# A change to a kernel

A Trainium2 kernel in raw Bass. Each change is traced through the code before it is run; then its result is given, and at the end why.

## The inputs

From the reference program:

~~~python
kernel_name = 'mk_adj_preln_d1_adj_r2_b8da49'
_drawn_inputs = setup_inputs
def setup_inputs(seed: int=0):
    np.random.seed(seed)
    _w = jnp.asarray
    def _rec_inputs():
        import jax
        import jax.numpy as jnp
        _gk = jax.random.key(seed)
        x = 7.22e-05 + 1 * jax.random.normal(jax.random.fold_in(_gk, 1), (32, 256, 1024), jnp.float32)
        _w = (1.0 + jnp.arange(256, dtype=jnp.float32)) ** (-0.5)
        _w = _w / _w.mean()
        _pij = jnp.clip(0.0078125 * _w[:, None] * _w[None, :], 0.0, 1.0)
        _a = jax.random.uniform(jax.random.fold_in(_gk, 2), (256, 256)) < _pij
        _a = jnp.logical_or(_a, jnp.swapaxes(_a, -1, -2))
        _a = jnp.logical_or(_a, jnp.eye(256, dtype=bool))
        _af = _a.astype(jnp.float32)
        _af = _af * jax.random.uniform(jax.random.fold_in(_gk, 3), (256, 256), jnp.float32, 0.05, 0.0885215)
        adj = _af
        return (x, adj)
    x, adj = _rec_inputs()
    def _L0_gnn_setup():
        import jax, jax.numpy as jnp
        import numpy as np
        B, S, N = (8, 256, 1024)
        HID = 256
        K = 8
        def _construct_adj(x, k):
            Bn, Sn, Nn = x.shape
            fv = x.mean(axis=1)
            nf = fv / jnp.linalg.norm(fv, axis=1, keepdims=True)
            sim = nf[:, :, None] * nf[:, None, :]
            kk = min(k, Nn - 1)
            _, idx = jax.lax.top_k(sim, kk + 1)
            idx = idx[..., 1:]
            b_ix = jnp.arange(Bn)[:, None, None]
            r_ix = jnp.arange(Nn)[None, :, None]
            adj = jnp.zeros((Bn, Nn, Nn), x.dtype).at[b_ix, r_ix, idx].set(1.0)
            adj = jnp.maximum(adj, jnp.swapaxes(adj, 1, 2))
            d = jnp.arange(Nn)
            adj = adj.at[:, d, d].set(1.0)
            return adj
        def _gc(x, adj, W, b):
            deg = adj.sum(axis=2, keepdims=True)
            deg = jnp.where(deg == 0, jnp.ones_like(deg), deg)
            h = x @ W.T + b
            return jnp.einsum('bij,bjh->bih', adj / deg, h)
        key = jax.random.key(seed)
        k0, k1, k2 = jax.random.split(key, 3)
        x = jax.random.normal(k0, (B, S, N), jnp.float32)
        W1 = jax.random.normal(k1, (HID, S), jnp.float32) * 0.02
        b1 = jnp.zeros((HID,), jnp.float32)
        W2 = jax.random.normal(k2, (S, HID), jnp.float32) * 0.02
        b2 = jnp.zeros((S,), jnp.float32)
        return {'x': x, 'W1': W1, 'b1': b1, 'W2': W2, 'b2': b2}
    _L0_gnn_all = _L0_gnn_setup()
    _L0_gnn_in = {k: v for k, v in _L0_gnn_all.items() if k in ('b1', 'b2')}
    del _L0_gnn_all
    return {'x': x, 'adj': adj, 'L0_gnn_b1': _L0_gnn_in['b1'], 'L0_gnn_b2': _L0_gnn_in['b2']}
def setup_inputs(seed=0):
    import zlib
    import numpy as np
    out = dict(_drawn_inputs(seed))
    spreads = {'L0_gnn_b1': (0.0, 0.555), 'L0_gnn_b2': (0.0, 0.1)}
    factors = {}
    for name, (base, spread) in spreads.items():
        noise = np.random.default_rng([zlib.crc32(name.encode()), seed]).standard_normal(out[name].shape)
        drawn = base * np.exp(spread * noise) if base else spread * noise
        out[name] = jnp.asarray(drawn.astype(out[name].dtype))
    for name, factor in factors.items():
        out[name] = (out[name] * factor).astype(out[name].dtype)
    return out
~~~

## The kernel

This version passes the check below. Parts that the changes do not touch are left out, as marked.

~~~python
import concourse.bass as bass
from concourse import mybir
from concourse.alu_op_type import AluOpType as ALU
from contextlib import ExitStack
ACT = mybir.ActivationFunctionType
AX = mybir.AxisListType
F32 = mybir.dt.float32
F32R = mybir.dt.float32r
BF16 = mybir.dt.bfloat16
B, S, N = 32, 256, 1024
P = 128
KC = S // P
HALF = 512
NH = N // HALF
GB = 2
NG = B // GB
RING = 3
CH = GB * KC
UNITS = GB * NH
TOPK = 8
NC = 8
ROWS = 32
R = GB * ROWS
PARTS = 2
NU = TOPK
U0 = 1
DEG = float(TOPK + 1)
EPS = 1e-5
BIG = 2.0 ** 100
PAD = 8
# ... lines 31 to 54 left out
MID = 10
LATE = 5
TK = 9
C_WANT, C_NEG, C_PICK = 0, 1, 2
C_BASE = C_PICK + 2 * GB * NC
C_CUT = C_BASE + 2 * GB * NC
C_ALL = C_CUT + P
def gnn_kernel(nc, x, adj_t, bias1, bias2, consts, out):
    x_v = x.rearrange("b (k p) n -> b p k n", p=P)
    out_v = out.rearrange("b (k p) n -> b p k n", p=P)
    t_rows = nc.dram_tensor("t_rows", (B, N), BF16, kind="Internal").ap()
    with ExitStack() as ctx:
        def sb(name, shape, dt=F32):
            return ctx.enter_context(nc.sbuf_tensor(name, shape, dt))
        def sem(name):
            return ctx.enter_context(nc.semaphore(name))
        xs = sb("xs", [P, RING, GB, KC, N])
        hi = sb("hi", [P, RING, GB, KC, N], F32R)
        lo = sb("lo", [P, RING, GB, KC, N], F32R)
        hf = sb("hf", [P, KC, N])
        y1 = sb("y1", [P, 2, KC, HALF])
        ob = sb("ob", [P, GB, KC, N])
        wt = sb("wt", [P, KC, S])
        wh = sb("wh", [P, KC, S], F32R)
        wl = sb("wl", [P, KC, S], F32R)
        cs = sb("cs", [P, C_ALL])
        b1 = sb("b1", [P, KC])
        b2 = sb("b2", [R, S])
        cut = sb("cut", [R, P], F32R)
        sums = sb("sums", [P, R], F32R)
        spare = sb("spare", [P, 8])
        ones = sb("ones", [R, P])
        fv = sb("fv", [R, N + PAD])
        top = sb("top", [R, 2, 8])
        code = sb("code", [R, N], BF16)
        tr = sb("tr", [R, N], BF16)
        onehot = sb("onehot", [R, RING, N], F32R)
        count = sb("count", [R, RING])
        count_r = sb("count_r", [R, RING, 2 * GB * NC])
        tmap = sb("tmap", [P, GB, N], BF16)
        junk = sb("junk", [P, 2, N], BF16)
# ... lines 96 to 113 left out
        pt = sb("pt", [P, 6, KC, GB])
        p2 = sb("p2", [P, RING, KC, GB, NC])
        acc = sb("acc", [P, RING, KC, GB, NH + 2])
        yu = sb("yu", [P, GB, KC, NU])
        snk = sb("snk", [P, 3, KC, GB])
        q2 = sb("q2", [P, KC, GB, ROWS])
        rx = sb("rx", [R, S])
        rh = sb("rh", [R, S], F32R)
        l2w = sb("l2w", [R, S], F32R)
        ps = [ctx.enter_context(nc.psum_tensor(f"ps{i}", [P, KC, HALF], F32)) for i in range(3)]
        pf = ctx.enter_context(nc.psum_tensor("pf", [P, N], F32))
        pf_n = pf[:, 0:2 * GB * NC]
        pf_q = pf[:, 64:64 + KC * GB * NC].rearrange("p (m c) -> p m c", m=KC)
        def bank_of(slot, unit):
            return (2 * UNITS * slot + unit) % 3
        def q2_bank(slot):
            return ps[bank_of(slot, UNITS + 2)][0:R, 0, 0:S]
        x_in = [[sem(f"x_in{s}{b}") for b in range(GB)] for s in range(RING)]
        loaded = sem("loaded")
        const_ready = sem("const_ready")
        b2_ready = sem("b2_ready")
        w_hi = sem("w_hi")
        w_ready = sem("w_ready")
# ... lines 137 to 146 left out
        fv_copied = sem("fv_copied")
# ... lines 148 to 158 left out
        bv_ready = sem("bv_ready")
# ... lines 160 to 162 left out
        l1_out = sem("l1_out")
# ... lines 164 to 169 left out
        l2w_step = sem("l2w_step")
        l2w_ready = sem("l2w_ready")
        l2_ps = sem("l2_ps")
        done = sem("done")
        stored = [sem(f"stored{b}") for b in range(GB)]
        def some(value):
            return not isinstance(value, int) or value > 0
        def hold(dve, s, value, column):
            dve.wait_ge(s, value)
            dve.memset(spare[:, column:column + 1], 0.0)
        def after(g, slot, lap, d):
            return g + d, (slot + d) % RING, lap + (slot + d) // RING
        def schedule(eng, body):
            body(-2, 1, -1, False, False, True)
            body(-1, 2, -1, False, True, True)
            body(0, 0, 0, True, True, True)
            laps = (NG - 3) // RING
            with eng.Fori(0, laps) as i:
                for j in range(RING):
                    g, slot = 3 * i + (1 + j), (1 + j) % RING
                    body(g, slot, i + (1 + j) // RING, True, True, True)
            for g in range(1 + RING * laps, NG):
                body(g, g % RING, g // RING, True, g + 1 < NG, g + 2 < NG)
        block = ctx.enter_context(nc.Block())
        @block.sync
        def _(sp):
            for dst, src in ((wt[:], adj_t.rearrange("(k p) o -> p k o", p=P)), (cs[:], consts),
                             (b1[:], bias1), (b2[:], bias2.to_broadcast([R, S]))):
                sp.dma_start(dst, src).then_inc(loaded, 16)
            def load(g, slot, b):
                sp.dma_start(xs[:, slot, b], x_v[g * GB + b]).then_inc(x_in[slot][b], 16)
            for g in range(RING):
                for b in range(GB):
                    load(g, g, b)
            def body(g, slot, lap, main, mid_, prep):
                def store(b):
                    sp.wait_ge(done, UNITS * g + NH * (b + 1))
                    sp.dma_start(out_v[g * GB + b], ob[:, b]).then_inc(stored[b], 16)
                if mid_:
                    q = g + 1
                    sp.wait_ge(t_ready, q + 1)
                    sp.dma_start(t_rows[bass.ds(q * GB, GB)], tr[0:R:ROWS, :]).then_inc(t_saved, 16)
                    sp.wait_ge(t_saved, 16 * (q + 1))
                    if some(GB * q):
                        sp.wait_ge(st_done, GB * q)
                    for b in range(GB):
                        sp.dma_start(tmap[:, b], t_rows[bass.ds(q * GB + b, 1)].to_broadcast([P, N])
                                     ).then_inc(t_spread, 16)
                if main:
                    for b in range(GB):
                        store(b)
                        if not isinstance(g, int) or g + RING < NG:
                            load(g + RING, slot, b)
            schedule(sp, body)
            for b in range(GB):
                sp.wait_ge(stored[b], 16 * NG)
        @block.tensor
        def _(pe):
            def product(dst, col, rows_hi, rows_lo, start, stop):
                for k in range(KC):
                    for w, r in ((wh, rows_hi), (wh, rows_lo), (wl, rows_hi)):
                        last = pe.matmul(dst, w[:, k, col * P:(col + 1) * P], r(k),
                                         start=(start and k == 0 and w is wh and r is rows_hi),
                                         stop=(stop and k == KC - 1 and w is wl))
                return last
            def unit_main(g, slot, b, half, bank, start_now=True):
                cols = slice(half * HALF, (half + 1) * HALF)
                for m in range(KC):
                    product(ps[bank][:, m], m, lambda k: hi[:, slot, b, k, cols],
                            lambda k: lo[:, slot, b, k, cols], True, False)
            def unit_rows(slot, b, half, bank, rows, signal):
                lanes = slice(b * ROWS, b * ROWS + PARTS * NC)
                for m in range(KC):
                    last = pe.matmul(ps[bank][:, m], rows(lanes, m),
                                     onehot[lanes, slot, half * HALF:(half + 1) * HALF],
                                     start=False, stop=True)
                last.then_inc(signal, 1)
            pe.wait_ge(const_ready, 4)
            pe.wait_ge(w_ready, 1)
            def body(g, slot, lap, main, mid_, prep):
                q, qs, ql = after(g, slot, lap, 1)
                p, pslot, plap = after(g, slot, lap, 2)
                def layer1(b, half):
                    u = b * NH + half
                    bank = bank_of(slot, u)
                    pe.wait_ge(lo_ready, CH * g + KC * (b + 1))
                    if u < 3:
                        if some(UNITS * g - UNITS + (u + 2)):
                            pe.wait_ge(done, UNITS * g - UNITS + (u + 2))
                    else:
                        pe.wait_ge(l1_out, UNITS * g + (u - 2))
                    if u == 0:
                        pe.wait_ge(class_ready, g + 1)
                    unit_main(g, slot, b, half, bank)
                    unit_rows(slot, b, half, bank, lambda lanes, m: cut[lanes, :], l1_ps)
                def layer2(u):
                    bank = bank_of(slot, UNITS + u)
                    if u < 3:
                        pe.wait_ge(l1_out, UNITS * g + (u + 2))
                    else:
                        pe.wait_ge(done, UNITS * g + (u - 2))
                    pe.wait_ge(lo2_ready, UNITS * g + u + 1)
                    unit_main(g, slot, u // NH, u % NH, bank)
                def layer2_rows(u):
                    bank = bank_of(slot, UNITS + u)
                    unit_rows(slot, u // NH, u % NH, bank,
                              lambda lanes, m: l2w[lanes, m * P:(m + 1) * P], l2_ps)
                def class_sizes():
                    if prep:
                        pe.wait_ge(fv_copied, GB * p + 1)
                    pe.wait_ge(count_ready, q + 1)
                    pe.matmul(pf_n, ones[:, :], count_r[:, qs], start=True, stop=True).then_inc(n_ready, 1)
                def times_q1():
                    pe.wait_ge(q1_ready, 3 * (q + 1))
                    for m in range(KC):
                        for k in range(KC):
                            last = pe.matmul(pf_q[:, m], wt[:, k, m * P:(m + 1) * P],
                                             q1[:, k].rearrange("p b c -> p (b c)"),
                                             start=(k == 0), stop=(k == KC - 1))
                    last.then_inc(wq1_ready, 1)
                def means(b):
                    if b == 0:
                        if some(g + 1):
                            pe.wait_ge(bv_ready, g + 1)
                        if some(GB * (g + 2)):
                            pe.wait_ge(fv_copied, GB * (g + 2))
                    elif mid_:
                        pe.wait_ge(bv_ready, q + 1)
                    else:
                        pe.wait_ge(fv_copied, GB * p + 1)
                    pe.wait_ge(lo_ready, CH * p + KC * (b + 1))
                    for half in range(NH):
                        cols = slice(half * HALF, (half + 1) * HALF)
                        for k in range(KC):
                            for part, t in enumerate((hi, lo)):
                                last = pe.matmul(pf[0:R, cols], sums[:], t[:, pslot, b, k, cols],
                                                 start=(k == 0 and part == 0),
                                                 stop=(k == KC - 1 and part == 1))
                    last.then_inc(fv_ready, 1)
                def times_q2():
                    pe.wait_ge(q2_ready, KC * (g + 1))
                    pe.wait_ge(l1_out, UNITS * (g + 1))
                    for k in range(KC):
                        last = pe.matmul(q2_bank(slot), q2[:, k].rearrange("p b c -> p (b c)"), wt[:, k],
                                         start=(k == 0), stop=(k == KC - 1))
                    last.then_inc(wq2_ready, 1)
                if main:
                    for u in range(UNITS):
                        layer1(u // NH, u % NH)
                    layer2(0)
                    layer2(1)
                    times_q2()
                if prep:
                    means(0)
                if main:
                    pe.wait_ge(l2w_ready, g + 1)
                    layer2_rows(0)
                    layer2_rows(1)
                    layer2(2)
                if mid_:
                    class_sizes()
                if main:
                    layer2_rows(2)
                    layer2(3)
                if mid_:
                    times_q1()
                if main:
                    layer2_rows(3)
                if prep:
                    means(1)
            schedule(pe, body)
        @block.scalar
        def _(act):
            act.wait_ge(loaded, 64)
            def body(g, slot, lap, main, mid_, prep):
                p, pslot, plap = after(g, slot, lap, 2)
                def root(b):
                    act.wait_ge(mv_ready, GB * p + b + 1)
                    act.activation(std[:, b], var[:, b], ACT.Sqrt).then_inc(std_ready, 1)
                def h_chunk(b, k):
                    if k == 0:
                        act.wait_ge(coef_ready, GB * p + b + 1)
                    if some(CH * p + KC * b + k - 1):
                        act.wait_ge(lo_ready, CH * p + KC * b + k - 1)
                    act.activation(hf[:, k], xs[:, pslot, b, k], ACT.Relu, bias=nbias[:, b, k:k + 1],
                                   scale=rstd[:, pslot, b, k:k + 1],
                                   accum_out=s_all[:, pslot, b, k:k + 1]).then_inc(h_ready, 1)
                def h_hi(b, k):
                    act.wait_ge(h_ready, CH * p + KC * b + k + 1)
                    if some(UNITS * (p - RING) + NH * (b + 1)):
                        act.wait_ge(l2_ps, UNITS * (p - RING) + NH * (b + 1))
                    act.activation(hi[:, pslot, b, k], hf[:, k], ACT.Copy).then_inc(hi_ready, 1)
                def means_copy(b):
                    act.wait_ge(fv_ready, GB * p + b + 1)
                    if b == 0 and some(p):
                        act.wait_ge(t_ready, p)
                    lanes = slice(b * ROWS, (b + 1) * ROWS)
                    act.activation(fv[lanes, 0:N], pf[lanes, :], ACT.Copy).then_inc(fv_copied, 1)
                def layer1_out(u):
                    b, half = u // NH, u % NH
                    bank = bank_of(slot, u)
                    if u == 0:
                        act.wait_ge(bv_ready, g + 1)
                    act.wait_ge(l1_ps, UNITS * g + u + 1)
                    if some(UNITS * g + u - 1):
                        act.wait_ge(lo2_ready, UNITS * g + u - 1)
                    bias = bv[:, slot, :, b]
                    first = U0 + NU if half == 0 else 0
                    for m in range(KC):
                        last = act.activation(y1[:, u % 2, m, first:], ps[bank][:, m, first:], ACT.Relu,
                                              bias=bias[:, m, 0:1], scale=1.0 / DEG,
                                              accum_out=acc[:, slot, m, b, half:half + 1])
                    if half == 0:
                        for m in range(KC):
                            act.activation(y1[:, u % 2, m, 0:U0], ps[bank][:, m, 0:U0], ACT.Relu,
                                           bias=bias[:, m, 0:1], scale=1.0 / DEG,
                                           accum_out=acc[:, slot, m, b, 2:3])
                            last = act.activation(yu[:, b, m], ps[bank][:, m, U0:U0 + NU], ACT.Relu,
                                                  bias=bias[:, m, 4:5], scale=rdeg[:, slot, b, 4:5],
                                                  accum_out=acc[:, slot, m, b, 3:4])
                    last.then_inc(l1_out, 1)
                    act.wait_ge(l1_out, UNITS * g + u + 1)
                    if half == 0:
                        act.activation(y1[:, u % 2, :, U0:U0 + NU], yu[:, b], ACT.Copy,
                                       scale=rdeg9[:, slot, b, 4:5]).then_inc(yu_scaled, 1)
                        act.wait_ge(yu_scaled, GB * g + b + 1)
                    act.activation(hi[:, slot, b, :, half * HALF:(half + 1) * HALF], y1[:, u % 2],
                                   ACT.Copy).then_inc(hi2_ready, 1)
                if prep:
                    root(0)
                if main:
                    layer1_out(0)
                if prep:
                    h_chunk(0, 0)
                    h_chunk(0, 1)
                if main:
                    layer1_out(1)
                if prep:
                    h_hi(0, 0)
                    h_hi(0, 1)
                if main:
                    layer1_out(2)
                    layer1_out(3)
                if prep:
                    root(1)
                    h_chunk(1, 0)
                    h_chunk(1, 1)
                    means_copy(0)
                    h_hi(1, 0)
                    h_hi(1, 1)
                    means_copy(1)
            schedule(act, body)
        @block.gpsimd
        def _(pool):
            def body(g, slot, lap, main, mid_, prep):
                p, pslot, plap = after(g, slot, lap, 2)
                STEPS = 12
                def h_lo(b, k):
                    pool.wait_ge(hi_ready, CH * p + KC * b + k + 1)
                    pool.tensor_tensor(lo[:, pslot, b, k], hf[:, k], hi[:, pslot, b, k].bitcast(F32),
                                       ALU.subtract).then_inc(lo_ready, 1)
                def y_lo(u):
                    b, cols = u // NH, slice(u % NH * HALF, (u % NH + 1) * HALF)
                    pool.wait_ge(hi2_ready, UNITS * g + u + 1)
                    pool.tensor_tensor(lo[:, slot, b, :, cols], y1[:, u % 2],
                                       hi[:, slot, b, :, cols].bitcast(F32),
                                       ALU.subtract).then_inc(lo2_ready, 1)
                def class_sums():
                    step = [0]
                    def add(o, a, b_, needs=True, op=ALU.add):
                        ins = pool.tensor_tensor(o, a, b_, op).then_inc(pool_step, 1)
                        step[0] += 1
                        pool.wait_ge(pool_step, STEPS * g + step[0])
                    n, v, o = nd[:, slot, 0], v1[:, slot], p2[:, slot]
                    pool.wait_ge(bv_ready, g + 1)
                    for m in range(KC):
                        add(nv[:, m], n, v[:, m], op=ALU.mult)
                    e = nv[:, :, :, 1:5:2]
                    add(pt[:, 0], nv[:, :, :, 1], nv[:, :, :, 3])
                    add(pt[:, 2], nv[:, :, :, 5], nv[:, :, :, 7])
                    add(o[:, :, :, 0], pt[:, 0], pt[:, 2])
                    add(o[:, :, :, 1], pt[:, 0], pt[:, 2])
                    add(pt[:, 1], nv[:, :, :, 2], nv[:, :, :, 6])
                    for c in (4, 5, 7):
                        add(o[:, :, :, c], o[:, :, :, 0], pt[:, 1])
                    add(pt[:, 3], pt[:, 2], nv[:, :, :, 6])
                    add(o[:, :, :, 2], pt[:, 3], v[:, :, :, 2])
                    assert step[0] == STEPS, step
                    pool.tensor_tensor(pt[:, 4], nv[:, :, :, 3], pt[:, 1], ALU.add).then_inc(p2_ready, 1)
                    pool.tensor_tensor(pt[:, 5], nv[:, :, :, 1], v[:, :, :, 3], ALU.add).then_inc(p2_ready, 1)
                    pool.wait_ge(p2_ready, 4 * g + 2)
                    pool.tensor_tensor(o[:, :, :, 6], pt[:, 4], pt[:, 2], ALU.add).then_inc(p2_ready, 1)
                    pool.tensor_tensor(o[:, :, :, 3], pt[:, 5], pt[:, 3], ALU.add).then_inc(p2_ready, 1)
                if main:
                    class_sums()
                    y_lo(0)
                    y_lo(1)
                if prep:
                    h_lo(0, 0)
                    h_lo(0, 1)
                if main:
                    y_lo(2)
                    y_lo(3)
                if prep:
                    h_lo(1, 0)
                    h_lo(1, 1)
            schedule(pool, body)
        @block.vector
        def _(dve):
            dve.memset(sums[:].bitcast(F32), 1.0).then_inc(const_ready, 1)
            dve.memset(ones[:], 1.0).then_inc(const_ready, 1)
            dve.memset(q2[:], 0.0).then_inc(const_ready, 1)
            dve.wait_ge(loaded, 64)
            dve.tensor_copy(cut[:], cs[0:R, C_CUT:C_CUT + P]).then_inc(const_ready, 1)
            dve.tensor_scalar(b2[:], b2[:], DEG, None, ALU.mult).then_inc(b2_ready, 1)
            dve.tensor_copy(wh[:], wt[:]).then_inc(w_hi, 1)
            dve.wait_ge(w_hi, 1)
            dve.tensor_tensor(wl[:], wt[:], wh[:].bitcast(F32), ALU.subtract).then_inc(w_ready, 1)
            def body(g, slot, lap, main, mid_, prep):
                q, qs, ql = after(g, slot, lap, 1)
                p, pslot, plap = after(g, slot, lap, 2)
                def stats(b):
                    dve.wait_ge(x_in[pslot][b], 16 * (plap + 1))
                    for k in range(KC):
                        for half in range(2):
                            dve.bn_stats(bn[:, k, half], xs[:, pslot, b, k, half * HALF:(half + 1) * HALF]
                                         ).then_inc(stats_done, 1)
                    hold(dve, stats_done, 4 * (GB * p + b + 1), b)
                    for k in range(KC):
                        dve.bn_aggr(mv[:, pslot, b, k], bn[:, k].rearrange("p a c -> p (a c)")
                                    ).then_inc(mv_done, 1)
                    dve.wait_ge(mv_done, 2 * (GB * p + b + 1))
                    dve.tensor_scalar(var[:, b], mv[:, pslot, b, :, 1], EPS, None, ALU.add
                                      ).then_inc(mv_ready, 1)
                def coefs(b):
                    at = 5 * (GB * p + b)
                    dve.wait_ge(std_ready, GB * p + b + 1)
                    dve.reciprocal(nw[:, 0], std[:, b]).then_inc(newton, 1)
                    dve.wait_ge(newton, at + 1)
                    dve.tensor_tensor(nw[:, 1], nw[:, 0], nw[:, 0], ALU.mult).then_inc(newton, 1)
                    dve.wait_ge(newton, at + 2)
                    dve.tensor_tensor(nw[:, 2], nw[:, 1], var[:, b], ALU.mult).then_inc(newton, 1)
                    dve.wait_ge(newton, at + 3)
                    dve.tensor_scalar(nw[:, 3], nw[:, 2], -0.5, 1.5, ALU.mult, ALU.add).then_inc(newton, 1)
                    dve.wait_ge(newton, at + 4)
                    dve.tensor_tensor(rstd[:, pslot, b], nw[:, 0], nw[:, 3], ALU.mult).then_inc(newton, 1)
                    dve.wait_ge(newton, at + 5)
                    dve.scalar_tensor_tensor(nbias[:, b], mv[:, pslot, b, :, 0], -1.0, rstd[:, pslot, b],
                                             ALU.mult, ALU.mult).then_inc(coef_ready, 1)
                def sum_neighbours(b):
                    dve.wait_ge(t_spread, 16 * GB * (q + 1))
                    if some(GB * q + b):
                        dve.wait_ge(st_done, GB * q + b)
                    for k in range(KC):
                        last = dve.scalar_tensor_tensor(junk[:, k], xs[:, qs, b, k], mv[:, qs, b, k, 0:1],
                                                        tmap[:, b], ALU.max, ALU.mult,
                                                        accum_out=s_max[:, b, k:k + 1])
                    last.then_inc(st_done, 1)
                def middle_a():
                    at = MID * q
                    dve.wait_ge(n_ready, q + 1)
                    dve.tensor_tensor(nd[:, qs].rearrange("p a b c -> p (a b c)"), pf_n,
                                      cs[:, C_BASE:C_BASE + 2 * GB * NC], ALU.add).then_inc(mid, 1)
                    dve.wait_ge(st_done, GB * (q + 1))
                    dve.scalar_tensor_tensor(s_t[:], mv[:, qs, :, :, 0], -float(TOPK), s_max[:],
                                             ALU.mult, ALU.add).then_inc(mid, 1)
                    for part, t in enumerate((hi, lo)):
                        dve.tensor_reduce(s_u[:, part], t[:, qs, :, :, U0:U0 + NU].bitcast(F32), AX.X, ALU.add
                                          ).then_inc(mid, 1)
                    dve.wait_ge(mid, at + 4)
                    dve.reciprocal(rdeg[:, qs], nd[:, qs, 1]).then_inc(mid, 1)
                    dve.tensor_tensor(s_t[:], s_t[:], rstd[:, qs], ALU.mult).then_inc(mid, 1)
                    dve.tensor_tensor(s_u[:, 2], s_u[:, 0], s_u[:, 1], ALU.add).then_inc(mid, 1)
                    dve.wait_ge(mid, at + 7)
                    dve.tensor_scalar(rdeg9[:, qs], rdeg[:, qs], DEG, None, ALU.mult).then_inc(mid, 1)
                    kb = "p b k -> p k b"
                    for src, cols in ((s_t[:], slice(0, NC, 4)), (s_u[:, 2], slice(2, NC, 4)),
                                      (s_all[:, qs], slice(1, NC, 2))):
                        n = NC // (cols.step)
                        dve.tensor_tensor(q1[:, :, :, cols],
                                          src.rearrange(kb).unsqueeze(3).to_broadcast([P, KC, GB, n]),
                                          rdeg[:, qs, :, cols].unsqueeze(1).to_broadcast([P, KC, GB, n]),
                                          ALU.mult).then_inc(q1_ready, 1)
                def middle_b():
                    dve.wait_ge(wq1_ready, q + 1)
                    for m in range(KC):
                        dve.tensor_scalar(bv[:, qs, m].rearrange("p b c -> p (b c)"), pf_q[:, m],
                                          b1[:, m:m + 1], None, ALU.add).then_inc(mid, 1)
                    dve.wait_ge(mid, MID * (q + 1))
                    dve.tensor_scalar(v1[:, qs], bv[:, qs], 0.0, None, ALU.max).then_inc(bv_ready, 1)
                def late_sums():
                    at = LATE * g
                    dve.wait_ge(p2_ready, 4 * (g + 1))
                    dve.wait_ge(l1_out, UNITS * (g + 1))
                    dve.tensor_tensor(snk[:, 0], acc[:, slot, :, :, 0], acc[:, slot, :, :, 1], ALU.add
                                      ).then_inc(late, 1)
# ... lines 566 to 582 left out
                def layer2_weights():
                    dve.wait_ge(wq2_ready, g + 1)
                    dve.tensor_tensor(rx[:], q2_bank(slot), b2[:], ALU.add).then_inc(l2w_step, 1)
                    dve.wait_ge(l2w_step, 2 * g + 1)
                    dve.tensor_copy(rh[:], rx[:]).then_inc(l2w_step, 1)
                    dve.wait_ge(l2w_step, 2 * g + 2)
                    dve.scalar_tensor_tensor(l2w[:], rh[:].bitcast(F32), cs[0:R, C_NEG:C_NEG + 1],
                                             rx[:], ALU.mult, ALU.add).then_inc(l2w_ready, 1)
                def final(u):
                    b, half = u // NH, u % NH
                    cols = slice(half * HALF, (half + 1) * HALF)
                    bank = bank_of(slot, UNITS + u)
                    dve.wait_ge(l2_ps, UNITS * g + u + 1)
                    if half == 0:
                        if some(16 * g):
                            dve.wait_ge(stored[b], 16 * g)
                    dve.scalar_tensor_tensor(ob[:, b, :, cols], ps[bank][:], 1.0 / DEG,
                                             xs[:, slot, b, :, cols], ALU.mult, ALU.add).then_inc(done, 1)
                at_k = TK * q
                def top_a():
                    dve.wait_ge(fv_copied, GB * (q + 1))
                    dve.memset(fv[:, N:N + PAD], -1.0).then_inc(topk, 1)
                    hold(dve, topk, at_k + 1, 2)
                    dve.max(top[:, 0], fv[:]).then_inc(topk, 1)
                    dve.tensor_scalar(code[:], fv[:, 0:N], 0.0, 2.0, ALU.is_equal, ALU.mult).then_inc(topk, 1)
                    dve.wait_ge(topk, at_k + 3)
                    dve.memset(top[:, 0, 1:8], -1.0).then_inc(topk, 1)
                    dve.tensor_scalar(code[:, U0:U0 + NU], code[:, U0:U0 + NU], 4.0, None, ALU.add
                                      ).then_inc(topk, 1)
                def top_b():
                    hold(dve, topk, at_k + 5, 3)
                    dve.match_replace(fv[:], top[:, 0], fv[:], -2.0).then_inc(topk, 1)
                    hold(dve, topk, at_k + 6, 4)
                    dve.max(top[:, 1], fv[:]).then_inc(topk, 1)
                def top_c():
                    hold(dve, topk, at_k + 7, 5)
                    dve.match_replace(fv[:], top[:, 1], fv[:], -3.0).then_inc(topk, 1)
                    if some(16 * q):
                        dve.wait_ge(t_saved, 16 * q)
                    dve.wait_ge(topk, at_k + 8)
                    dve.tensor_scalar(tr[:], fv[:, 0:N], -3.0, None, ALU.is_equal).then_inc(t_ready, 1)
                def classes():
                    dve.wait_ge(t_ready, q + 1)
                    dve.tensor_tensor(code[:], code[:], tr[:], ALU.add).then_inc(topk, 1)
                    dve.wait_ge(topk, at_k + TK)
                    dve.tensor_scalar(onehot[:, qs], code[:], cs[0:R, C_WANT:C_WANT + 1], None,
                                      ALU.is_equal, ALU.add, accum_out=count[:, qs:qs + 1]
                                      ).then_inc(class_ready, 1)
                    dve.wait_ge(class_ready, q + 1)
                    dve.tensor_scalar(count_r[:, qs], cs[0:R, C_PICK:C_PICK + 2 * GB * NC],
                                      count[:, qs:qs + 1], None, ALU.mult).then_inc(count_ready, 1)
                if prep:
                    stats(0)
                    coefs(0)
                if mid_:
                    top_a()
                    top_b()
                    top_c()
                    classes()
                if prep:
                    stats(1)
                if main:
                    late_sums()
                if prep:
                    coefs(1)
                if mid_:
                    sum_neighbours(0)
                if main:
                    layer2_weights()
                if mid_:
                    sum_neighbours(1)
                if main:
                    final(0)
                    final(1)
                if mid_:
                    middle_a()
                if main:
                    final(2)
                if mid_:
                    middle_b()
                if main:
                    final(3)
            schedule(dve, body)
_OUT = (B, S, N)
def kernel(x, adj, L0_gnn_b1, L0_gnn_b2):
    import numpy as np
    import concourse.bacc as bacc
    from concourse.bass_utils import run_bass_kernel_spmd
    nc = bacc.Bacc("TRN2", target_bir_lowering=False, num_devices=1, dynamic_dma_scratch_size=1024)
    arrays = {
        "x_dram": np.ascontiguousarray(x),
        "adj_t_dram": np.ascontiguousarray(np.asarray(adj).T),
        "b1_dram": np.ascontiguousarray(np.asarray(L0_gnn_b1).reshape(KC, P).T),
        "b2_dram": np.ascontiguousarray(np.asarray(L0_gnn_b2).reshape(1, S)),
        "consts_dram": node_class_constants(),
    }
    args = [nc.dram_tensor(name, a.shape, mybir.dt.from_np(a.dtype), kind="ExternalInput").ap()
            for name, a in arrays.items()]
    out = nc.dram_tensor("out_dram", _OUT, F32, kind="ExternalOutput").ap()
    gnn_kernel(nc, *args, out)
    r = run_bass_kernel_spmd(nc, [arrays], core_ids=[0])
    return r.results[0]["out_dram"]
~~~

## The check

Each version is built for the chip and then run in the instruction-level simulator with its race detector on. The run must end, and the outputs must be finite and agree with the reference within bounds. A version can fail by a data race, a semaphore race, a deadlock, NaN or inf, wrong values, a read of memory that it has not written, or a refusal by the build. The simulator fills memory that was never written with NaN and refuses most reads of bytes that still belong to an earlier tile.

## Change 1, to the kernel above

~~~diff
--- before.py
+++ after.py
@@ -81,7 +81,7 @@
         b1 = sb("b1", [P, KC])
         b2 = sb("b2", [R, S])
         cut = sb("cut", [R, P], F32R)
-        sums = sb("sums", [P, R], F32R)
+        sums = sb("sums", [P, P], F32R)
         spare = sb("spare", [P, 8])
         ones = sb("ones", [R, P])
         fv = sb("fv", [R, N + PAD])
@@ -124,10 +124,12 @@
         pf = ctx.enter_context(nc.psum_tensor("pf", [P, N], F32))
         pf_n = pf[:, 0:2 * GB * NC]
         pf_q = pf[:, 64:64 + KC * GB * NC].rearrange("p (m c) -> p m c", m=KC)
-        def bank_of(slot, unit):
-            return (2 * UNITS * slot + unit) % 3
+        L1_TURN = (0, 2, 4, 5)
+        L2_TURN = (6, 7, 2 * UNITS + 1, 2 * UNITS + 3)
+        def bank_of(slot, turn):
+            return (2 * UNITS * slot + turn) % 3
         def q2_bank(slot):
-            return ps[bank_of(slot, UNITS + 2)][0:R, 0, 0:S]
+            return ps[bank_of(slot, L1_TURN[3])][0:R, 0, 0:S]
         x_in = [[sem(f"x_in{s}{b}") for b in range(GB)] for s in range(RING)]
         loaded = sem("loaded")
         const_ready = sem("const_ready")
@@ -180,16 +182,16 @@
         def after(g, slot, lap, d):
             return g + d, (slot + d) % RING, lap + (slot + d) // RING
         def schedule(eng, body):
-            body(-2, 1, -1, False, False, True)
-            body(-1, 2, -1, False, True, True)
-            body(0, 0, 0, True, True, True)
+            body(-2, 1, -1, False, False, False, True)
+            body(-1, 2, -1, False, False, True, True)
+            body(0, 0, 0, False, True, True, True)
             laps = (NG - 3) // RING
             with eng.Fori(0, laps) as i:
                 for j in range(RING):
                     g, slot = 3 * i + (1 + j), (1 + j) % RING
-                    body(g, slot, i + (1 + j) // RING, True, True, True)
-            for g in range(1 + RING * laps, NG):
-                body(g, g % RING, g // RING, True, g + 1 < NG, g + 2 < NG)
+                    body(g, slot, i + (1 + j) // RING, True, True, True, True)
+            for g in range(1 + RING * laps, NG + 1):
+                body(g, g % RING, g // RING, True, g < NG, g + 1 < NG, g + 2 < NG)
         block = ctx.enter_context(nc.Block())
         @block.sync
         def _(sp):
@@ -201,10 +203,16 @@
             for g in range(RING):
                 for b in range(GB):
                     load(g, g, b)
-            def body(g, slot, lap, main, mid_, prep):
-                def store(b):
-                    sp.wait_ge(done, UNITS * g + NH * (b + 1))
+            def body(g, slot, lap, prev, main, mid_, prep):
+                def store(g, b):
                     sp.dma_start(out_v[g * GB + b], ob[:, b]).then_inc(stored[b], 16)
+                def more(g):
+                    return not isinstance(g, int) or g < NG
+                if prev:
+                    sp.wait_ge(done, UNITS * g)
+                    if more(g + 2):
+                        load(g + 2, (slot + 2) % RING, 1)
+                    store(g - 1, 1)
                 if mid_:
                     q = g + 1
                     sp.wait_ge(t_ready, q + 1)
@@ -216,10 +224,10 @@
                         sp.dma_start(tmap[:, b], t_rows[bass.ds(q * GB + b, 1)].to_broadcast([P, N])
                                      ).then_inc(t_spread, 16)
                 if main:
-                    for b in range(GB):
-                        store(b)
-                        if not isinstance(g, int) or g + RING < NG:
-                            load(g + RING, slot, b)
+                    sp.wait_ge(done, UNITS * g + NH)
+                    if more(g + RING):
+                        load(g + RING, slot, 0)
+                    store(g, 0)
             schedule(sp, body)
             for b in range(GB):
                 sp.wait_ge(stored[b], 16 * NG)
@@ -246,33 +254,41 @@
                 last.then_inc(signal, 1)
             pe.wait_ge(const_ready, 4)
             pe.wait_ge(w_ready, 1)
-            def body(g, slot, lap, main, mid_, prep):
+            def body(g, slot, lap, prev, main, mid_, prep):
                 q, qs, ql = after(g, slot, lap, 1)
                 p, pslot, plap = after(g, slot, lap, 2)
-                def layer1(b, half):
-                    u = b * NH + half
-                    bank = bank_of(slot, u)
+                def layer1(u):
+                    b, half = u // NH, u % NH
+                    bank = bank_of(slot, L1_TURN[u])
                     pe.wait_ge(lo_ready, CH * g + KC * (b + 1))
-                    if u < 3:
-                        if some(UNITS * g - UNITS + (u + 2)):
-                            pe.wait_ge(done, UNITS * g - UNITS + (u + 2))
-                    else:
-                        pe.wait_ge(l1_out, UNITS * g + (u - 2))
                     if u == 0:
                         pe.wait_ge(class_ready, g + 1)
+                    if u == 0 and some(g):
+                        pe.wait_ge(l1_out, UNITS * g)
+                        pe.wait_ge(l2w_ready, g)
+                    if u == 1 and some(g):
+                        pe.wait_ge(done, UNITS * g - 2)
+                    if u == 2 and some(g):
+                        pe.wait_ge(done, UNITS * g - 1)
+                    if u == 3:
+                        pe.wait_ge(l1_out, UNITS * g + 2)
                     unit_main(g, slot, b, half, bank)
                     unit_rows(slot, b, half, bank, lambda lanes, m: cut[lanes, :], l1_ps)
-                def layer2(u):
-                    bank = bank_of(slot, UNITS + u)
-                    if u < 3:
-                        pe.wait_ge(l1_out, UNITS * g + (u + 2))
-                    else:
-                        pe.wait_ge(done, UNITS * g + (u - 2))
+                def layer2(g, slot, u):
                     pe.wait_ge(lo2_ready, UNITS * g + u + 1)
-                    unit_main(g, slot, u // NH, u % NH, bank)
-                def layer2_rows(u):
-                    bank = bank_of(slot, UNITS + u)
-                    unit_rows(slot, u // NH, u % NH, bank,
+                    if u == 0 and some(g):
+                        pe.wait_ge(done, UNITS * g)
+                    if u == 1:
+                        pe.wait_ge(l1_out, UNITS * g + 3)
+                    if u == 2:
+                        pe.wait_ge(done, UNITS * g + 1)
+                    if u == 3 and main:
+                        pe.wait_ge(l1_out, UNITS * g + 5)
+                    if u == 3 and not main:
+                        pe.wait_ge(l2w_ready, g + 1)
+                    unit_main(g, slot, u // NH, u % NH, bank_of(slot, L2_TURN[u]))
+                def layer2_rows(slot, u):
+                    unit_rows(slot, u // NH, u % NH, bank_of(slot, L2_TURN[u]),
                               lambda lanes, m: l2w[lanes, m * P:(m + 1) * P], l2_ps)
                 def class_sizes():
                     if prep:
@@ -287,22 +303,20 @@
                                              q1[:, k].rearrange("p b c -> p (b c)"),
                                              start=(k == 0), stop=(k == KC - 1))
                     last.then_inc(wq1_ready, 1)
-                def means(b):
+                def means(p, pslot, b):
                     if b == 0:
-                        if some(g + 1):
-                            pe.wait_ge(bv_ready, g + 1)
-                        if some(GB * (g + 2)):
-                            pe.wait_ge(fv_copied, GB * (g + 2))
-                    elif mid_:
-                        pe.wait_ge(bv_ready, q + 1)
+                        if some(GB * p):
+                            pe.wait_ge(fv_copied, GB * p)
                     else:
                         pe.wait_ge(fv_copied, GB * p + 1)
+                        if some(p):
+                            pe.wait_ge(bv_ready, p)
                     pe.wait_ge(lo_ready, CH * p + KC * (b + 1))
                     for half in range(NH):
                         cols = slice(half * HALF, (half + 1) * HALF)
                         for k in range(KC):
                             for part, t in enumerate((hi, lo)):
-                                last = pe.matmul(pf[0:R, cols], sums[:], t[:, pslot, b, k, cols],
+                                last = pe.matmul(pf[:, cols], sums[:], t[:, pslot, b, k, cols],
                                                  start=(k == 0 and part == 0),
                                                  stop=(k == KC - 1 and part == 1))
                     last.then_inc(fv_ready, 1)
@@ -313,35 +327,40 @@
                         last = pe.matmul(q2_bank(slot), q2[:, k].rearrange("p b c -> p (b c)"), wt[:, k],
                                          start=(k == 0), stop=(k == KC - 1))
                     last.then_inc(wq2_ready, 1)
-                if main:
-                    for u in range(UNITS):
-                        layer1(u // NH, u % NH)
-                    layer2(0)
-                    layer2(1)
+                def rest_of_last(u):
+                    layer2(g - 1, (slot - 1) % RING, u)
+                    layer2_rows((slot - 1) % RING, u)
+                if main:
+                    layer1(0)
+                if mid_:
+                    means(q, qs, 1)
+                if prev:
+                    rest_of_last(2)
+                if main:
+                    layer1(1)
+                if prev:
+                    rest_of_last(3)
+                if main:
+                    layer1(2)
+                    layer1(3)
+                if prep:
+                    means(p, pslot, 0)
+                if main:
+                    layer2(g, slot, 0)
                     times_q2()
-                if prep:
-                    means(0)
-                if main:
+                    layer2(g, slot, 1)
                     pe.wait_ge(l2w_ready, g + 1)
-                    layer2_rows(0)
-                    layer2_rows(1)
-                    layer2(2)
+                    layer2_rows(slot, 0)
+                    layer2_rows(slot, 1)
                 if mid_:
                     class_sizes()
-                if main:
-                    layer2_rows(2)
-                    layer2(3)
-                if mid_:
                     times_q1()
-                if main:
-                    layer2_rows(3)
-                if prep:
-                    means(1)
             schedule(pe, body)
         @block.scalar
         def _(act):
             act.wait_ge(loaded, 64)
-            def body(g, slot, lap, main, mid_, prep):
+            def body(g, slot, lap, prev, main, mid_, prep):
+                q, qs, ql = after(g, slot, lap, 1)
                 p, pslot, plap = after(g, slot, lap, 2)
                 def root(b):
                     act.wait_ge(mv_ready, GB * p + b + 1)
@@ -359,7 +378,7 @@
                     if some(UNITS * (p - RING) + NH * (b + 1)):
                         act.wait_ge(l2_ps, UNITS * (p - RING) + NH * (b + 1))
                     act.activation(hi[:, pslot, b, k], hf[:, k], ACT.Copy).then_inc(hi_ready, 1)
-                def means_copy(b):
+                def means_copy(p, b):
                     act.wait_ge(fv_ready, GB * p + b + 1)
                     if b == 0 and some(p):
                         act.wait_ge(t_ready, p)
@@ -367,7 +386,7 @@
                     act.activation(fv[lanes, 0:N], pf[lanes, :], ACT.Copy).then_inc(fv_copied, 1)
                 def layer1_out(u):
                     b, half = u // NH, u % NH
-                    bank = bank_of(slot, u)
+                    bank = bank_of(slot, L1_TURN[u])
                     if u == 0:
                         act.wait_ge(bv_ready, g + 1)
                     act.wait_ge(l1_ps, UNITS * g + u + 1)
@@ -395,11 +414,12 @@
                         act.wait_ge(yu_scaled, GB * g + b + 1)
                     act.activation(hi[:, slot, b, :, half * HALF:(half + 1) * HALF], y1[:, u % 2],
                                    ACT.Copy).then_inc(hi2_ready, 1)
+                if main:
+                    layer1_out(0)
+                if mid_:
+                    means_copy(q, 1)
                 if prep:
                     root(0)
-                if main:
-                    layer1_out(0)
-                if prep:
                     h_chunk(0, 0)
                     h_chunk(0, 1)
                 if main:
@@ -411,17 +431,16 @@
                     layer1_out(2)
                     layer1_out(3)
                 if prep:
+                    means_copy(p, 0)
                     root(1)
                     h_chunk(1, 0)
                     h_chunk(1, 1)
-                    means_copy(0)
                     h_hi(1, 0)
                     h_hi(1, 1)
-                    means_copy(1)
             schedule(act, body)
         @block.gpsimd
         def _(pool):
-            def body(g, slot, lap, main, mid_, prep):
+            def body(g, slot, lap, prev, main, mid_, prep):
                 p, pslot, plap = after(g, slot, lap, 2)
                 STEPS = 12
                 def h_lo(b, k):
@@ -485,7 +504,7 @@
             dve.tensor_copy(wh[:], wt[:]).then_inc(w_hi, 1)
             dve.wait_ge(w_hi, 1)
             dve.tensor_tensor(wl[:], wt[:], wh[:].bitcast(F32), ALU.subtract).then_inc(w_ready, 1)
-            def body(g, slot, lap, main, mid_, prep):
+            def body(g, slot, lap, prev, main, mid_, prep):
                 q, qs, ql = after(g, slot, lap, 1)
                 p, pslot, plap = after(g, slot, lap, 2)
                 def stats(b):
@@ -588,14 +607,13 @@
                     dve.wait_ge(l2w_step, 2 * g + 2)
                     dve.scalar_tensor_tensor(l2w[:], rh[:].bitcast(F32), cs[0:R, C_NEG:C_NEG + 1],
                                              rx[:], ALU.mult, ALU.add).then_inc(l2w_ready, 1)
-                def final(u):
+                def final(g, slot, u):
                     b, half = u // NH, u % NH
                     cols = slice(half * HALF, (half + 1) * HALF)
-                    bank = bank_of(slot, UNITS + u)
+                    bank = bank_of(slot, L2_TURN[u])
                     dve.wait_ge(l2_ps, UNITS * g + u + 1)
-                    if half == 0:
-                        if some(16 * g):
-                            dve.wait_ge(stored[b], 16 * g)
+                    if half == 0 and some(g):
+                        dve.wait_ge(stored[b], 16 * g)
                     dve.scalar_tensor_tensor(ob[:, b, :, cols], ps[bank][:], 1.0 / DEG,
                                              xs[:, slot, b, :, cols], ALU.mult, ALU.add).then_inc(done, 1)
                 at_k = TK * q
@@ -634,9 +652,14 @@
                 if prep:
                     stats(0)
                     coefs(0)
+                if prev:
+                    final(g - 1, (slot - 1) % RING, 2)
                 if mid_:
                     top_a()
                     top_b()
+                if prev:
+                    final(g - 1, (slot - 1) % RING, 3)
+                if mid_:
                     top_c()
                     classes()
                 if prep:
@@ -651,17 +674,13 @@
                     layer2_weights()
                 if mid_:
                     sum_neighbours(1)
-                if main:
-                    final(0)
-                    final(1)
-                if mid_:
                     middle_a()
                 if main:
-                    final(2)
+                    final(g, slot, 0)
                 if mid_:
                     middle_b()
                 if main:
-                    final(3)
+                    final(g, slot, 1)
             schedule(dve, body)
 _OUT = (B, S, N)
 def kernel(x, adj, L0_gnn_b1, L0_gnn_b2):
~~~

### Trace

1. Hunks in order.
- `sums` grows from [P, R] to [P, P].
- `bank_of` takes a turn; `L1_TURN` is (0,2,4,5), `L2_TURN` is (6,7,9,11); `q2_bank` uses turn 5.
- `schedule` gains `prev` and a body for g = 16.
- SP: b=1 store and reload move to the next body; loads precede stores.
- PE: units 2 and 3 of layer 2 run in the next body; new waits on `done`, `l1_out`, `l2w_ready`; `means` is split over two bodies and writes `pf[:, cols]`.
- ACT: `means_copy(q, 1)` moves after `layer1_out(0)`, `means_copy(p, 0)` before `root(1)`.
- Pool: signature only.
- DVE: `final` takes g and slot; units 2 and 3 surround `top_a`/`top_b`.

2. Space: is 256 more bytes per partition too many? xs, hi and lo take 147456. hf, y1, ob: 32768, giving 180224. The three weights: 6144, giving 186368. cs (194 words) through ones: 776+8+1024+512+256+32+512, giving 189488. fv, top, code, tr: 8288, giving 197776. onehot, count, count_r, tmap, junk: 20876, giving 218652. pt through l2w: 4432, giving 223084. The unprinted small tensors, sized by their uses, are near 2272, giving about 225356. Against 229376 less 1024 of scratch, about 2996 remained, so 256 fits, though the hidden sizes are an estimate. PSUM is unchanged: three tensors of two banks plus two for `pf`.

3. Schedule. `laps` = 13//3 = 4, so the loop covers g = 1..12 and the tail 13..16. At 16: prev true, main, mid_ and prep false. At 15: main only besides prev. At 14: mid_ but no prep. In the loop p reaches 14 and `load(g + RING)` reaches 15, both inside NG.

4. Bank rotation. The base is 2*slot mod 3, and each next group adds 2, across the wrap too (1+2 = 0). With base 0 the previous base is 1. PE order and `ps` tensor: L1(0)=0, old L2(2)=1, L1(1)=2, old L2(3)=0, L1(2)=1, L1(3)=2, L2(0)=0, q2=2, L2(1)=1, next L1(0)=2. Each reuse, against its former user:
- L1(0) follows old L1(3) and old q2: `l1_out` 4g and `l2w_ready` g, the latter after `rx` is read.
- Old L2(2) follows old L2(0): `done` 4(g-1)+1.
- L1(1) follows old L2(1): `done` 4g-2.
- Old L2(3) follows L1(0): `l1_out` 4(g-1)+5 = 4g+1.
- L1(2) follows old L2(2): `done` 4g-1.
- L1(3) follows L1(1): `l1_out` 4g+2.
- L2(0) follows old L2(3): `done` 4g.
- q2 follows L1(3): `l1_out` 4(g+1). L2(1) follows L1(2): `l1_out` 4g+3.
Every one matches its last reader.

5. Edges of that rotation. At g=0 L2(0) has no `done` wait and its bank was L1(0)'s. `lo2_ready` 1 comes from `y_lo(0)`, behind `hi2_ready`, issued after ACT waits `l1_out` 1; ordered. At body 16 old L2(3) waits `l2w_ready` 16, after q2 was read, and `lo2_ready` 64 implies the L1(3) read. At g=1 the values are `done` 2, 3 and 4 for L1(1), L1(2) and L2(0).

6. Accumulation: does an interposed start clear an open group? L2(0) stays open while times_q2 and L2(1) run, but these lie in other `ps` tensors. The Trainium skill's PSUM page confines a `first_mm` clear to the output's bank, so the `start=False` rows still add. `l2_ps` keeps order 0,1,2,3.

7. `pf`. means(q,1) waits `fv_copied` GB*q+1 (lanes 0..31 copied) and `bv_ready` q, from `middle_b` of the former group; that follows `middle_a` through `mid`, so pf_n and pf_q are read on all 128 partitions. means(p,0) waits `fv_copied` GB*p, the copy of (q,1). class_sizes waits GB*p+1. Without prep, at g=14, no such wait exists; could it overwrite `pf` under the copy of (15,1)? `count_ready` 16 follows `classes`, after `top_a` waited `fv_copied` 32. Closed. The extra columns of `sums` are covered by `memset(sums[:]...)` before `const_ready` 4.

8. `fv`. means_copy(p,0) waits `t_ready` p = g+2, which `top_c` for q gives, after its last fv read. means_copy(q,1) follows means_copy(q,0) on ACT, so that wait covers it. `top_a` wants both copies: `fv_copied` 2(q+1).

9. Deadlock, middle body. DVE coefs(0) needs root(0), which follows layer1_out(0) and means_copy(q,1); these need only L1(0) and means(q,1), whose waits were met in body g-1. DVE then takes final 2 and tops. PE old L2(3) needs l1_out 4g+1; L2(0) needs `done` 4g, given by final 3 before `top_c`. stats(1) needs SP's load after `done` 4g, already given. late_sums needs layer1_out(3), which precedes means_copy(p,0) on ACT. coefs(1) needs root(1), after `t_ready` p, earlier on DVE. layer2_weights needs times_q2; class_sizes needs `l2w_ready` g+1, earlier on DVE; middle_a then proceeds. h_hi(1) needs `l2_ps` 4g, from old rows 3. No cycle. In bodies -2 and -1, means(0,0) has no prior wait, means(0,1) needs `fv_copied` 1 and means(1,0) needs 2; all are produced.

10. Ring buffers with the longer life. hi/lo b=1 of g-1 is rewritten by h_hi(1) only after `l2_ps` 4(p-3)+4 = 4g, old rows 3. onehot of g-2 is rewritten by classes in body g, after DVE waited `l2_ps` 4(g-1) in body g-1. l2w of g-1 is rewritten after final(g-1,3) waited `l2_ps` 4g. late_sums is partly left out; its q2 write follows the earlier `wq2_ready` wait on DVE.

11. DMA. load(g+2, slot+2, 1) overwrites group g-1's b=1 slot after `done` 4g; load(g+3, slot, 0) comes after 4g+2. Their older readers precede those finals. ob[:,1] of g-1 is stored before final(g,2) waits `stored` 16*g. At g=1 the loop's final waits `stored[1]` 0, met at once. SP issues store(g-1,0) in its body g-1, so final(g,0) is served. Body 16 stores group 15's b=1, and the closing waits ask 256 on each.

12. No fault stands. The riskiest new access is old L2(3) overwriting L1(0)'s banks, closed by `pe.wait_ge(l1_out, UNITS * g + 5)`. Some risk remains in the unprinted sizes and late_sums lines. The forecast is a pass.

Verdict before the run: it passes the check (chance of passing: 90 in 100).

### Result

The version passed the check.

## Why change 1 passed

A near version deadlocked:

~~~text
DeadlockException: Deadlock detected!
simulate(): machine quiescent with 34 timeline(s) still parked — deadlock:
  core 0 I-1515: parked on SemWait { wait: SyncWait { sync_type: semaphore, id: 137, ant_name: Some("l1_out"), wait_mode: sem_ge_imm, wait_value: Some(65), wait_reg: None }, receive_overhead_ns: 29 }
  core 0 I-275: parked on SemWait { wait: SyncWait { sync_type: semaphore, id: 147, ant_name: Some("done"), wait_mode: sem_ge_imm, wait_value: Some(64), wait_reg: None }, receive_overhead_ns: 0 }
[cut]
~~~

From that version to this one:

~~~diff
--- before.py
+++ after.py
@@ -283,6 +283,8 @@
                     if u == 2:
                         pe.wait_ge(done, UNITS * g + 1)
-                    if u == 3:
+                    if u == 3 and main:
                         pe.wait_ge(l1_out, UNITS * g + 5)
+                    if u == 3 and not main:
+                        pe.wait_ge(l2w_ready, g + 1)
                     unit_main(g, slot, u // NH, u % NH, bank_of(slot, L2_TURN[u]))
                 def layer2_rows(slot, u):
~~~

The place most easily broken is body 16. There `main` is false, so no `layer1` and no `layer1_out` runs, yet `rest_of_last(3)` still finishes group 15.

Inside `layer2` the parameter g is 15. `pe.wait_ge(l1_out, UNITS * g + 5)` would therefore ask for 65. Each of 16 groups increments `l1_out` once per unit, so it ends at 64. That is the near version's message: I-1515, likely on PE, parked at `l1_out` 65. I-275, likely SP in body 16 at `sp.wait_ge(done, UNITS * g)`, is parked at `done` 64, since the last `final` waits on rows that PE never issued.

`if u == 3 and main` keeps that wait for bodies whose own `layer1(0)` took the bank. In body 16 the bank is (0 + 11) % 3 = 2, last used by `q2_bank` at (0 + 5) % 3 = 2. Its reader is the `rx` add, and `pe.wait_ge(l2w_ready, g + 1)` asks 16, reached only after that read. So the last trip is both reachable and ordered.

The deciding rule comes from the code: a wait's value must not exceed the increments issued. The message confirms it. The earlier kernel completed each group in its own body, so its layer 2 waits never counted a following group.

On a chip. No chip run of this version is shown, and a pass in the simulator leaves that open.

The trace in hindsight. The forecast was right. Step 5 decided it: "At body 16 old L2(3) waits `l2w_ready` 16, after q2 was read" covers exactly the trip where the near version stopped, though it does not say that the alternative value 65 exceeds the 64 increments.

Two statements are false as written. Step 9 says "means(0,0) has no prior wait"; it waits `lo_ready` 2, from `pe.wait_ge(lo_ready, CH * p + KC * (b + 1))`, which `h_lo` in body -2 supplies. The same step says of layer1_out(0) and means_copy(q,1) that "these need only L1(0) and means(q,1)"; `layer1_out(0)` also waits `bv_ready` g+1 and, past group 0, `lo2_ready` 4g-1, both supplied in body g-1, so the conclusion holds.

Step 2's total rests on a guess of 2272 bytes for unprinted tensors, and step 10 leans on partly unprinted `late_sums`. The pass settles that the build found room and that the simulator reported no race there.

To carry over. When part of a loop body's work is moved into the next body, evaluate every moved wait in the added final trip, and compare its value with the total increments that semaphore ever receives. Where the producer no longer runs, check which earlier use of the bank the replacement wait must cover.
